# A change to a kernel

A Trainium2 kernel in raw Bass. Each change is traced through the code before it is run; then its result is given, and at the end why.

## The inputs

From the reference program:

~~~python
kernel_name = 'mk_adaln_d2_jaxref_r4_621a87'
~~~

The reference program's inputs, by name, type and shape:

~~~text
L0_attn_x: float32 [4, 1024, 256]
L0_attn_W_in: float32 [256, 1024]
L0_attn_conv_w: float32 [512, 4]
L0_attn_conv_b: float32 [512]
L0_attn_W_x: float32 [512, 33]
L0_attn_dt_w: float32 [512]
L0_attn_dt_b: float32 [512]
L0_attn_A_log: float32 [512, 16]
L0_attn_D: float32 [512]
L0_attn_W_out: float32 [512, 256]
L0_ffn_Wr: float32 [256, 8]
L0_ffn_W1: float32 [8, 256, 384]
L0_ffn_W2: float32 [8, 384, 256]
L0_ffn_W3: float32 [8, 256, 384]
L0_c: float32 [4, 256]
L0_wmod: float32 [256, 1536]
L1_attn_Wqkv: float32 [3072, 256]
L1_attn_Wo: float32 [256, 1024]
L1_ffn_gate_w: float32 [16, 256]
L1_ffn_w1: float32 [16, 256, 512]
L1_ffn_w2: float32 [16, 512, 256]
L1_c: float32 [4, 256]
L1_wmod: float32 [256, 1536]
~~~

## The kernel

This version passes the check below. Parts that the changes do not touch are left out, as marked.

~~~python
from contextlib import ExitStack
import numpy as np
import concourse.bass as bass
from concourse import mybir
ALU = mybir.AluOpType
ACT = mybir.ActivationFunctionType
F32 = mybir.dt.float32
U32, I32 = mybir.dt.uint32, mybir.dt.int32
AX_X = mybir.AxisListType.X
P = 128
B, T, E = 4, 1024, 256
TILES = B * T // P
TPB = T // P
KE = E // P
# ... lines 15 to 17 left out
CH = 512
CPB = T // CH
CT = CH // P
# ... lines 21 to 30 left out
HEADS, DH = 8, 128
# ... lines 32 to 93 left out
def phase_mamba(nc, d, sh):
    with ExitStack() as ctx:
        sb = lambda name, shape: ctx.enter_context(nc.sbuf_tensor(name, shape, F32))
        ps = lambda name, shape: ctx.enter_context(nc.psum_tensor(name, shape, F32))
        sem = ctx.enter_context(Semaphores(nc, "ss_"))
        CHUNKS, HALVES, GH = B * CPB, MD // 2, NS // 2
        HS, GS = 2 * NS, 4
# ... lines 101 to 132 left out
        mod_rows = own_h[0:6 * B].rearrange("p n m t -> p (n m t)")[:, 0:2 * E].rearrange("p (l e) -> p l e", l=2)
# ... lines 134 to 143 left out
        S = {n: sem(n) for n in names}
        b_loaded = [sem(f"b_loaded{i}") for i in range(RING_B)]
        c_loaded = [sem(f"c_loaded{i}") for i in range(RING_C)]
        x_in = [sem(f"x_in{i}") for i in range(6)]
# ... lines 148 to 255 left out
        def _(pe):
# ... lines 257 to 340 left out
            def sum_states(c, k):
# ... lines 342 to 348 left out
                last = k % HS >= HS - 2
# ... lines 350 to 359 left out
            def out_product(c, pair):
# ... lines 361 to 369 left out
                mm.then_inc(S["out_done"], 1)
# ... lines 371 to 407 left out
        def _(act):
# ... lines 409 to 428 left out
            def take_main(c, m):
# ... lines 430 to 436 left out
                if c % CPB == 0:
                    nc.scalar.copy(tail[:, m, :], proj_ps[m % 2][:, CH - DC + 1:]).then_inc(S["head_set"], 1)
# ... lines 439 to 449 left out
            def take_z(c, m):
# ... lines 451 to 455 left out
                nc.scalar.copy(gate_of(c, m // 2)[:, m % 2, :], proj_ps[m % 2][:]).then_inc(S["z_copied"], 1)
# ... lines 457 to 460 left out
            def copy_bc(c):
# ... lines 462 to 464 left out
                nc.scalar.copy(bc_sb[0:2 * NS, :], proj_ps[0][0:2 * NS, :]).then_inc(S["bc_copied"], 1)
# ... lines 466 to 499 left out
            def keep_own(c, hf, g):
                first = hf * HS + g * GS
                act.wait_ge(S["scanned"], scans_to(c, first + GS - 1))
                nc.scalar.copy(state[:, first:first + GS], own_h[:].rearrange("p n m t -> p (n m) t")[:, :, CH - 1]).then_inc(S["own_kept"], 1)
            def take_y(c, m):
                hf, par = m // 2, m % 2
                act.wait_ge(S["summed"], ((c * HALVES + hf) * NV + NV - 1) * GS + 2 + par + 1)
                if par == 0:
                    act.wait_ge(S["dbx_ready"], groups_to(c, hf, GH - 1))
                nc.scalar.copy(u[:, c % 2, m, :], y_ps[par][:]).then_inc(S["y_taken"], 1)
            def take_out(c, pair):
                tile = c * CT + 2 * pair
                act.wait_ge(S["out_done"], c * 2 + pair + 1)
                nc.scalar.copy(sh.x[:, tile:tile + 2, :], proj_ps[pair][:].rearrange("p (i e) -> p i e", i=2)).then_inc(S["out_added"], 1)
# ... lines 514 to 649 left out
        def _(dve):
# ... lines 651 to 698 left out
            def copy_mod():
                dve.wait_ge(S["turned_mod"], 1)
                nc.vector.tensor_copy(mod_rows, rows_ps).then_inc(S["mod_copied"], 1)
# ... lines 702 to 723 left out
            def keep_state(c, s):
                dve.wait_ge(S["scanned"], scans_to(c, s))
                nc.vector.tensor_copy(state[:, s:s + 1], da_ps[s % RING_DA][:, CH - 1:CH]).then_inc(S["states_kept"], 1)
            def output(c, s):
                at, v = c * GC + s // GS, hc_at(c, s)
                if c % CPB == 0:
                    dve.wait_ge(S["states_kept"], hc_at(c // CPB, s) + 1)
                else:
                    dve.wait_ge(S["scanned"], scans_to(c, s))
                if v >= RING_H:
                    dve.wait_ge(S["summed"], v + 1 - RING_H)
                if s % GS == 0:
                    dve.wait_ge(c_loaded[at % RING_C], 16 * (at // RING_C + 1))
                nc.vector.tensor_tensor(hc[:, v % RING_H, :], da_ps[s % RING_DA][:], c_all[:, at % RING_C, s % GS // 2, :],
                                        ALU.mult).then_inc(S["hc_ready"], 1)
# ... lines 739 to 743 left out
            dve.wait_ge(x_in[0], 16)
# ... lines 745 to 758 left out
            dve.wait_ge(x_in[1], 16)
# ... lines 760 to 768 left out
            for b in range(1, B):
                dve.wait_ge(x_in[1 + b], 16)
# ... lines 771 to 792 left out
def phase_route(nc, d, sh):
    NE = EXPERTS0
    RT = 4
    with ExitStack() as ctx:
        sb = lambda name, shape, dt=F32: ctx.enter_context(nc.sbuf_tensor(f"rt_{name}", shape, dt))
        ps = lambda name, shape: ctx.enter_context(nc.psum_tensor(f"rt_{name}", shape, F32))
        sem = ctx.enter_context(Semaphores(nc, "rt_"))
        gate_w = sb("gate_w", [P, KE, NE])
        half = sb("half", [P, 4, E])
# ... lines 802 to 822 left out
        before = sb("before", [P, NE, TILES])
# ... lines 824 to 836 left out
        (mods_in, gate_in, var_ready, std_ready, chain, half_ready, row_ready, row_turned, turn_copied, logits_done,
         logits_copied, consts_ready, score_ready, masks_ready, ranked, gap_ready, exp_ready, meta_ready, meta_stored, lane_hot, block_hot, block_set, held_done,
         pool_chain) = (
            sem(n) for n in ("mods_in gate_in var_ready std_ready chain half_ready row_ready row_turned turn_copied logits_done "
# ... lines 841 to 845 left out
        def _(sp):
            load_mods(sp, d, sh, 0, 1, mods_in)
            sp.dma_start(gate_w[:], d["L0_ffn_Wr"].rearrange("(k p) n -> p k n", p=P)).then_inc(gate_in, 16)
            with sp.Fori(0, B) as b:
                for th in range(CPB):
                    sp.wait_ge(row_ready, b * TPB + (th + 1) * CT + 4)
# ... lines 852 to 886 left out
        def _(act):
            act.wait_ge(var_ready, 1)
            nc.scalar.activation(sh.var[:], sh.var[:], ACT.Sqrt).then_inc(std_ready, 1)
            with act.Fori(0, B) as b:
                for j in range(TPB):
                    act.wait_ge(row_turned, b * TPB + j + 1 + TPB)
                    act.wait_ge(logits_done, b * TPB + j + 1)
                    nc.scalar.copy(h_tr[:, j % RT], turned[j % RT][:]).then_inc(turn_copied, 1)
                act.wait_ge(logits_done, b * TPB + TPB + RT)
                nc.scalar.copy(logits[:, bass.ds(b * TPB, TPB), :], logit_ps[:]).then_inc(logits_copied, 1)
# ... lines 897 to 901 left out
        def _(pe):
# ... lines 903 to 905 left out
            pe.sem_inc(row_ready, 4)
# ... lines 907 to 909 left out
            pe.wait_ge(gate_in, 16)
            with pe.Fori(0, B) as b:
                def turn(j):
                    pe.wait_ge(row_ready, b * TPB + j + 5)
                    pe.wait_ge(turn_copied, b * TPB + j + 1)
                    for k in range(KE):
                        last = nc.tensor.transpose(turned[j % RT][:, k, :], row8[:, j, k * P:(k + 1) * P], sh.ident[:])
                    last.then_inc(row_turned, 1)
                def product(j):
# ... lines 919 to 921 left out
                    for k in range(KE):
                        last = nc.tensor.matmul(logit_ps[:, j, :], h_tr[:, j % RT, k, :], gate_w[:, k, :],
                                                start=(k == 0), stop=(k == KE - 1))
                    last.then_inc(logits_done, 1)
# ... lines 926 to 934 left out
            for b in range(B):
                pe.wait_ge(lane_hot, b + 1)
                pe.wait_ge(block_set, b + 1)
                for k in range(2):
                    for j in range(TPB):
                        last = nc.tensor.matmul(held_ps[:], hot_lane[:, b % 2, k, j, :], hot_block[:, b % 2, k, j, :],
                                                start=(b == 0 and k == 0 and j == 0), stop=(b == B - 1 and k == 1 and j == TPB - 1))
                last.then_inc(held_done, 1)
        @block.vector
        def _(dve):
# ... lines 945 to 967 left out
            nc.vector.tensor_tensor(sh.weight[:, 1], top[:, 1], top[:, 0], ALU.subtract).then_inc(gap_ready, 1)
# ... lines 969 to 973 left out
            nc.vector.tensor_tensor(meta[:, :, 1], sh.weight[:, 0], meta[:, :, 2], ALU.subtract).then_inc(meta_ready, 1)
# ... lines 975 to 1014 left out
def phase_experts0(nc, d, sh):
    U = 4
    with ExitStack() as ctx:
        sb = lambda name, shape: ctx.enter_context(nc.sbuf_tensor(f"e0_{name}", shape, F32))
        ps = lambda name, shape: ctx.enter_context(nc.psum_tensor(f"e0_{name}", shape, F32))
# ... lines 1020 to 1025 left out
        pt = sb("pt", [P, 2, MH0, P])
# ... lines 1027 to 1032 left out
        x_in = [sem(f"x_in{i}") for i in range(U)]
# ... lines 1034 to 1050 left out
        def _(sp):
            sp.dma_start(sh.w_qkv[:], d["wqkvT"].rearrange("(k p) (h c f) -> p k h c f", p=P, h=HEADS, c=3)).then_inc(sh.att_w_in, 16)
        @block.gpsimd
        def _(pool):
            def gather(j):
# ... lines 1056 to 1058 left out
                nc.gpsimd.indirect_dma_start(out=xs[:, j % U, :], out_offset=None, in_=d["rows0"],
                                             in_offset=bass.IndirectOffsetOnAxis(ap=sh.gather_i[:, j:j + 1], axis=0)).then_inc(x_in[j % U], 16)
# ... lines 1061 to 1069 left out
            pool.wait_ge(sh.x_stored, 16 * B * CPB)
# ... lines 1071 to 1078 left out
        def _(pe):
            def turn_x(j, r, q):
                pe.wait_ge(x_in[r], q * 16 + 16)
                if not early(j, 1):
                    pe.wait_ge(x_copied, j)
                for k in range(KE):
                    last = nc.tensor.transpose(x_ps[:, k, :], xs[:, r, k * P:(k + 1) * P], sh.ident[:])
                last.then_inc(x_turned, 1)
            def hidden(j, r):
# ... lines 1088 to 1091 left out
                for i, out_ps in ((0, h_ps), (1, g_ps)):
                    for k in range(KE):
                        last = nc.tensor.matmul(out_ps[r % 2][:], xt[:, r % 2, k, :], w13[:, e, i, k, :],
                                                start=(k == 0), stop=(k == KE - 1))
                last.then_inc(h_done, 1)
            def turn_p(j, r):
# ... lines 1098 to 1100 left out
                for m in range(MH0):
                    last = nc.tensor.transpose(p_ps[:, m, :], prod[:, r % 2, m * P:(m + 1) * P], sh.ident[:])
                last.then_inc(p_turned, 1)
            def output(j, r):
                e = nc.tensor.value_load(sh.owner_i[0:1, bass.ds(j, 1)], min_val=0, max_val=EXPERTS0 - 1)
                pe.wait_ge(p_copied, j + 1)
                if not early(j, 1):
                    pe.wait_ge(y_copied, j)
                for m in range(MH0):
                    last = nc.tensor.matmul(y_ps[:], pt[:, r % 2, m, :], w2[:, e, m, :], start=(m == 0), stop=(m == MH0 - 1))
                last.then_inc(y_done, 1)
# ... lines 1112 to 1126 left out
        def _(act):
            def copy_x(j, r):
# ... lines 1129 to 1131 left out
                nc.scalar.copy(xt[:, r % 2], x_ps[:]).then_inc(x_copied, 1)
# ... lines 1133 to 1144 left out
        def _(dve):
            def copy_p(j, r):
# ... lines 1147 to 1149 left out
                nc.vector.tensor_copy(pt[:, r % 2], p_ps[:]).then_inc(p_copied, 1)
# ... lines 1151 to 1155 left out
            def read_weight(j, r, q):
                dve.wait_ge(x_in[r], q * 16 + 16)
# ... lines 1158 to 1187 left out
            for b in range(1, B):
                nc.vector.tensor_tensor(sh.mods[:, 1, b, :], sh.mods[:, 2, b, :], sh.mods[:, 2, b - 1, :], ALU.subtract).then_inc(steps_set, 1)
# ... lines 1190 to 1194 left out
def phase_experts1(nc, d, sh):
    S1 = CAP1 // P
    HALF = CAP1 // 2
    with ExitStack() as ctx:
        sb = lambda name, shape: ctx.enter_context(nc.sbuf_tensor(f"e1_{name}", shape, F32))
        ps = lambda name, shape: ctx.enter_context(nc.psum_tensor(f"e1_{name}", shape, F32))
# ... lines 1201 to 1215 left out
        w1_in, w2_in, x_in = ([sem(f"{n}{i}") for i in range(2)] for n in ("w1_in", "w2_in", "x_in"))
# ... lines 1217 to 1232 left out
        def _(sp):
            sp.dma_start(sh.mods[:, 2], d["mod_rows"][1, 5].partition_broadcast(P)).then_inc(mods_in, 16)
            def load(e, r, q):
# ... lines 1236 to 1238 left out
                sp.dma_start(xs[:, r], d["slots1"][bass.ds(e * CAP1, CAP1), :].rearrange("(t p) f -> p t f", p=P)).then_inc(x_in[r], 16)
# ... lines 1240 to 1265 left out
        def _(pe):
            def turn_x(e, r, q, t):
                if t == 0:
                    pe.wait_ge(x_in[r], q * 16 + 16)
                if not early(e, 1) or t >= 2:
                    pe.wait_ge(x_copied, e * S1 + t - 1)
                for k in range(KE):
                    last = nc.tensor.transpose(x_ps[(r + t) % 2][:, k, :], xs[:, r, t, k * P:(k + 1) * P], sh.ident[:])
                last.then_inc(x_turned, 1)
            def hidden(e, r, q):
                pe.wait_ge(x_copied, (e + 1) * S1)
                pe.wait_ge(w1_in[r], q * 16 + 16)
                for n in range(NH):
# ... lines 1279 to 1281 left out
                    for k in range(KE):
                        last = nc.tensor.matmul(h_ps[n % 4][:], w1[:, r, k, m * P:(m + 1) * P],
                                                xt[:, k, part * HALF:(part + 1) * HALF], start=(k == 0), stop=(k == KE - 1))
                    last.then_inc(h_done, 1)
            def output(e, r, q, t):
                if t == 0:
                    pe.wait_ge(h_act, (e + 1) * NH)
                    pe.wait_ge(w2_in[r], q * 16 + 16)
                if not early(e, 1) or t >= 2:
                    pe.wait_ge(y_copied, e * S1 + t - 1)
                for m in range(MF1):
                    last = nc.tensor.matmul(y_ps[(r + t) % 2][:], hid[:, m, t * P:(t + 1) * P], w2[:, r, m, :],
                                            start=(m == 0), stop=(m == MF1 - 1))
                last.then_inc(y_done, 1)
            def body(e, r, q):
                hidden(e, r, q)
                for t in range(S1):
                    if exists(e + 1):
                        turn_x(e + 1, 1 - r, q + r, t)
                    output(e, r, q, t)
# ... lines 1302 to 1315 left out
        def _(dve):
# ... lines 1317 to 1322 left out
            def read_meta(e, r, q):
                meta = lambda n: xs[:, r, :, E + n]
                dve.wait_ge(x_in[r], q * 16 + 16)
# ... lines 1326 to 1334 left out
                for b in range(1, B):
                    nc.vector.tensor_scalar(later[:, r, b - 1], meta(0), float(b * T), None, ALU.is_gt)
                dve.wait_ge(meta_chain, e * META_OPS + 4)
                nc.vector.scalar_tensor_tensor(out=row_i[:, r], in0=row[:], scalar=-1.0, in1=meta(0), op0=ALU.add, op1=ALU.add).then_inc(rows_set, 1)
            def gate_rows(e, r, b):
                before = sh.mods[:, 2, 0, :]
                for t in range(S1):
# ... lines 1342 to 1344 left out
                    nc.vector.scalar_tensor_tensor(out=gate_row[:, t, :], in0=sh.mods[:, 1, b, :], scalar=later[:, r, b - 1, t:t + 1], in1=before,
# ... lines 1346 to 1363 left out
            for b in range(1, B):
                nc.vector.tensor_tensor(sh.mods[:, 1, b, :], sh.mods[:, 2, b, :], sh.mods[:, 2, b - 1, :], ALU.subtract).then_inc(steps_set, 1)
# ... lines 1366 to 1371 left out
def phase_attention(nc, d, sh):
    R = 2
    SCALE = float(1.0 / np.sqrt(np.float32(DH)))
    N = HEADS * TPB
# ... lines 1376 to 1381 stand in the diff
        sem = ctx.enter_context(Semaphores(nc, "at_"))
        w_qkv = sh.w_qkv
        w_o = sb("w_o", [P, HEADS, E])
        pos = sb("pos", [P, T])
        rows = sb("rows", [P, 4, E])
        hidden_pos = sb("later", [P, P])
        h_b = sb("h_b", [P, CPB, KE, CH])
# ... lines 1389 to 1405 stand in the diff
        tri, ones = sb("tri", [P, P]), sb("ones", [P, P])
        chances, cand, rank, both, iota_e, scores = (sb(n, [P, TPB, NE]) for n in "chances cand rank both iota_e scores".split())
        mask = sb("mask", [P, 2, TPB, NE])
        run_on, plus, before = (sb(n, [P, NE, TPB]) for n in "run_on plus before".split())
        so_far, offs, spare = sb("so_far", [P, NE]), sb("offs", [P, NE]), sb("spare", [P, 1])
# ... lines 1411 to 1425 stand in the diff
        NORM, TURN, COPY = N - 11, N - 8, N - 7
        def batches(eng, body):
            body(0, True, False)
# ... lines 1429 to 1432 left out
        def _(sp):
            for th in range(CPB):
                at = slice(th * CT, (th + 1) * CT)
# ... lines 1436 to 1455 stand in the diff
            nc.gpsimd.memset(hidden_pos[:], 0.0).then_inc(S["later_set"], 1)
            pool.wait_ge(S["later_set"], 1)
            nc.gpsimd.affine_select(out=hidden_pos[:], in_=hidden_pos[:], compare_op=ALU.is_ge, fill=-3e38, base=0,
# ... lines 1459 to 1468 left out
            for dst, pattern, base, step in ((iota_e, [[0, TPB], [1, NE]], 0, 0), (offs, [[CAP1, NE]], 0, 0), (spare, [[0, 1]], NE * CAP1, 1),
                                             (token, [[P, TILES]], 1, 1)):
                nc.gpsimd.iota(dst[:], pattern=pattern, base=base, channel_multiplier=step,
# ... lines 1472 to 1486 left out
        def bank(n):
            return s_ps[n // 2 % 2][:, (n % 2) * CH:(n % 2 + 1) * CH]
# ... lines 1489 to 1491 left out
        def _(pe):
            for name in ("qk_done", "qk_ready", "out_added", "pv_done", "attn_ready", "copied0", "copied1", "h_copied"):
# ... lines 1494 to 1497 left out
            def turn_rows(nb, j):
                pe.wait_ge(S["row_ready"], nb * TPB + j + 1)
                pe.wait_ge(S["h_copied"], nb * TPB + j + 1)
                if j == 0:
                    pe.wait_ge(S["qk_ready"], nb * (HEADS * PIECES) + 1)
                for k in range(KE):
                    last = nc.tensor.transpose(qk_ps[:, k * P:(k + 1) * P], rows[:, j % 4, k * P:(k + 1) * P], sh.ident[:])
                last.then_inc(S["row_turned"], 1)
            def turn_pair(rb, pair):
                pe.wait_ge(S["r_row_ready"], rb * TPB + 2 * pair + 2)
                for j in range(2):
                    for k in range(KE):
                        last = nc.tensor.transpose(qk_ps[:, (j * KE + k) * P:(j * KE + k + 1) * P], r_rows[:, 2 * pair + j, k * P:(k + 1) * P],
                                                   sh.ident[:])
                last.then_inc(S["r_turned_done"], 1)
            def logits(rb, pair):
                pe.wait_ge(S["r_turn_copied"], rb * PAIRS + pair + 1)
                for j in range(2):
                    for k in range(KE):
                        last = nc.tensor.matmul(qk_ps[:, j * NE:(j + 1) * NE], r_turned[:, j, k, :], gate_w[:, k, :],
                                                start=(k == 0), stop=(k == KE - 1))
                last.then_inc(S["logits_done"], 1)
            def count_before(rb):
                pe.wait_ge(S["masks_ready"], rb + 1)
# ... lines 1522 to 1528 stand in the diff
            def batch(b, first_batch, last_batch):
                def project(h, i):
                    out = piece_bank(h, i)
                    if h > 0:
                        pe.wait_ge(S["qk_ready"], b * (HEADS * PIECES) + h * PIECES + i + 1)
                    elif i >= 4:
                        pe.wait_ge(S["qk_ready"], b * (HEADS * PIECES) + i - 2)
                    if i < 4:
                        for k in range(KE):
                            last = nc.tensor.matmul(out, w_qkv[:, k, h, i // 2, :], h_b[:, i % 2, k, :], start=(k == 0), stop=(k == KE - 1))
                    else:
                        for t in range(CT):
                            at = slice(t * P, (t + 1) * P)
                            for k in range(KE):
                                last = nc.tensor.matmul(out[:, at], h_b[:, i % 2, k, at], w_qkv[:, k, h, 2, :], start=(k == 0), stop=(k == KE - 1))
                    last.then_inc(S["qk_done"], 1)
                def score(n):
                    h, i = n // TPB, n % TPB
                    if i == 0:
                        pe.wait_ge(S["qk_ready"], b * (HEADS * PIECES) + h * PIECES + (4 if h else PIECES) + 1)
                    if n >= 2:
                        pe.wait_ge(S["exp_done"], b * N + n - 1)
                    for part in range(i // CT + 1):
                        end = min((i + 1) * P, (part + 1) * CH)
                        last = nc.tensor.matmul(s_ps[n % 2][:, part * CH:end], qk[:, h % 2, 0, i * P:(i + 1) * P],
                                                qk[:, h % 2, 1, part * CH:end], start=True, stop=True)
                    last.then_inc(S["scored"], 1)
                def turn(n):
                    i = n % TPB
                    pe.wait_ge(S["normed"], b * N + n + 1)
                    for half in range(i // CT + 1):
                        pe.wait_ge(S[f"copied{half}"], (b * N + n + 1) if half == 0 else (b * (N // 2) + n // TPB * CT + i - CT + 1))
# ... lines 1561 to 1577 stand in the diff
                    for h in range(HEADS):
                        last = nc.tensor.matmul(bank(t)[:, 0:E], attn[:, h, t * P:(t + 1) * P], w_o[:, h, :],
                                                start=(h == 0), stop=(h == HEADS - 1))
                    last.then_inc(S["out_done"], 1)
                pe.wait_ge(S["h_copied"], b * TPB + TPB + 1)
# ... lines 1583 to 1589 stand in the diff
                        pe.wait_ge(S["chances_ready"], (b - 1) * PAIRS + R_PAIR.index(n - 1) + 1)
                    if not first_batch and n - 1 == RANK:
                        pe.wait_ge(S["rank_taken"], b)
                    if n < N and n % TPB in PROJECT and n // TPB + 1 < HEADS:
                        project(n // TPB + 1, PROJECT.index(n % TPB))
                    if 2 <= n < N + 2:
                        turn(n - 2)
                    if not first_batch and (n in R_PAIR or n == RANK):
                        pe.wait_ge(S["qk_ready"], b * (HEADS * PIECES) + (n // TPB + 1) * PIECES + (3 if n % TPB else 0) + 1)
                        if n == RANK:
                            count_before(b - 1)
                        else:
# ... lines 1602 to 1613 stand in the diff
                if pair:
                    pe.wait_ge(S["chances_ready"], (B - 1) * PAIRS + pair)
                turn_pair(B - 1, pair)
# ... lines 1617 to 1620 left out
        def _(act):
# ... lines 1622 to 1625 left out
            def copy_pair(rb, pair):
                act.wait_ge(S["r_turned_done"], rb * PAIRS + pair + 1)
                nc.scalar.copy(r_turned, qk_ps[:].rearrange("p (j k t) -> p j k t", j=2, k=KE)).then_inc(S["r_turn_copied"], 1)
# ... lines 1629 to 1632 left out
            def copy_rows(nb, j):
                act.wait_ge(S["row_turned"], nb * TPB + j + 5)
                if j == 0:
                    act.wait_ge(S["qk_done"], nb * (HEADS * PIECES) + 1)
                nc.scalar.copy(h_b[:, j // CT, :, (j % CT) * P:(j % CT + 1) * P],
# ... lines 1638 to 1641 left out
            def batch(b, first_batch, last_batch):
                def exponential(n):
                    i = n % TPB
                    act.wait_ge(S["bias_ready"], b * N + n + 1)
                    if n >= 3:
                        act.wait_ge(S[f"turned{(n - 3) % TPB // CT}"],
                                    (b * N + n - 2) if (n - 3) % TPB < CT else (b * (N // 2) + (n - 3) // TPB * CT + (n - 3) % TPB - CT + 1))
                    nc.scalar.activation(probs[:, n % 3, 0:(i + 1) * P], s_ps[n % 2][:, 0:(i + 1) * P], ACT.Exp,
                                         bias=small[:, n % 4, 1:2], scale=SCALE, accum_out=small[:, n % 4, 2:3]).then_inc(S["exp_done"], 1)
                def copy_turned(n):
                    i = n % TPB
# ... lines 1653 to 1661 stand in the diff
                    if not last_batch and COPY <= n < COPY + TPB:
                        copy_rows(b + 1, n - COPY)
                    if n >= 2:
# ... lines 1665 to 1667 left out
                    if n < N:
                        exponential(n)
                    if n == ROOT:
# ... lines 1671 to 1680 left out
        def _(dve):
            STATS_OPS = 6
            def stats(nb, j):
# ... lines 1684 to 1686 left out
                else:
                    dve.wait_ge(S["x_in"], nb * 32)
                nc.vector.tensor_tensor(sh.x[:, tile, :], sh.x[:, tile, :], more[:, j, :], ALU.add).then_inc(S["summed"], 1)
                dve.wait_ge(S["summed"], tile + 1)
                nc.vector.bn_stats(sh.stats[:, tile, :], sh.x[:, tile, :]).then_inc(S["stats_in"], 1)
            def variance(nb, which=""):
# ... lines 1693 to 1703 left out
                link(nc.vector.tensor_tensor(dif, stat(1), stat(4), ALU.subtract))
# ... lines 1705 to 1709 left out
                at = bass.ds(nb * TPB, TPB)
                dve.wait_ge(S[f"std{which}_ready"], nb + 1)
                nc.vector.reciprocal(sh.rstd[:, at], sh.var[:, at]).then_inc(S[f"rstd{which}_ready"], 1)
# ... lines 1713 to 1725 stand in the diff
                link_count[0] += 1
                ins.then_inc(S["pick_chain"], 1)
                dve.wait_ge(S["pick_chain"], rb * ROUTE_OPS + link_count[0])
# ... lines 1729 to 1746 left out
            def take_ranks(rb):
# ... lines 1748 to 1756 left out
                linked(rb, v.tensor_tensor(before[:], before[:], of_tile, ALU.subtract))
                v.tensor_tensor(rank[:], in_tile, before[:].rearrange("p e t -> p t e"), ALU.add).then_inc(S["rank_taken"], 1)
            def slots(rb):
# ... lines 1760 to 1767 left out
                linked(rb, v.scalar_tensor_tensor(out=slot[:], in0=slot[:], scalar=spare[:, 0:1], in1=valid[:], op0=ALU.subtract, op1=ALU.mult))
# ... lines 1769 to 1771 left out
            def weights(rb):
# ... lines 1773 to 1781 left out
                linked(rb, v.tensor_tensor(meta(1), meta(1), meta(2), ALU.subtract))
            def normalise_rows(nb, j):
# ... lines 1784 to 1787 left out
                nc.vector.scalar_tensor_tensor(out=rows[:, j % 4, :], in0=sh.x[:, tile, :], scalar=sh.mean[:, bass.ds(tile, 1)],
                                               in1=sh.mods[:, 1, nb, :], op0=ALU.subtract, op1=ALU.mult).then_inc(S["half_ready"], 1)
                dve.wait_ge(S["half_ready"], tile + 1)
                nc.vector.scalar_tensor_tensor(out=rows[:, j % 4, :], in0=rows[:, j % 4, :], scalar=sh.rstd[:, bass.ds(tile, 1)],
                                               in1=sh.mods[:, 0, nb, :], op0=ALU.mult, op1=ALU.add).then_inc(S["row_ready"], 1)
            for j in range(TPB):
                stats(0, j)
            variance(0)
            invert(0)
            dve.wait_ge(S["mods_in"], 16)
# ... lines 1798 to 1804 stand in the diff
                def take_piece(h, i):
                    dve.wait_ge(S["qk_done"], b * (HEADS * PIECES) + h * PIECES + i + 2)
                    if i == 0 and h >= 2:
                        dve.wait_ge(S["scored"], b * N + (h - 1) * TPB)
                    if i < 4:
# ... lines 1810 to 1816 stand in the diff
                    i = n % TPB
                    diagonal = s_ps[n % 2][:, i * P:(i + 1) * P]
                    dve.wait_ge(S["scored"], b * N + n + 1)
                    nc.vector.tensor_tensor(diagonal, diagonal, hidden_pos[:], ALU.add).then_inc(S["masked"], 1)
                    dve.wait_ge(S["masked"], b * N + n + 1)
                    nc.vector.reduce_max(small[:, n % 4, 0:1], s_ps[n % 2][:, 0:(i + 1) * P], AX_X).then_inc(S["max_taken"], 1)
                    dve.wait_ge(S["max_taken"], b * N + n + 1)
                    nc.vector.tensor_scalar(small[:, n % 4, 1:2], small[:, n % 4, 0:1], -SCALE, None, ALU.mult).then_inc(S["bias_ready"], 1)
                def normalise(n):
                    i = n % TPB
                    dve.wait_ge(S["exp_done"], b * N + n + 1)
                    nc.vector.reciprocal(small[:, n % 4, 3:4], small[:, n % 4, 2:3]).then_inc(S["inverted"], 1)
# ... lines 1829 to 1843 stand in the diff
                        if n == VAR:
                            variance(b + 1)
                        if n == INVERT:
                            invert(b + 1)
                    if not first_batch:
                        if n == VAR:
                            variance(b - 1, "2")
                        if n == INVERT:
# ... lines 1852 to 1861 left out
                    if n < N:
                        maximum(n)
                    if 1 <= n <= N:
                        normalise(n - 1)
                    if n < N and n % TPB in PROJECT and n // TPB + 1 < HEADS:
# ... lines 1867 to 1872 stand in the diff
                    nc.vector.tensor_tensor(sh.x[:, tile, :], sh.x[:, tile, :], gated[:, t % 2, :], ALU.add).then_inc(S["chain"], 1)
                    dve.wait_ge(S["chain"], tile + 1)
                    nc.vector.bn_stats(sh.stats[:, tile, :], sh.x[:, tile, :]).then_inc(S["stats2_in"], 1)
# ... lines 1876 to 1885 left out
def program(nc, d):
    sh = Shared()
    with ExitStack() as ctx:
        sb = lambda name, shape, dt=F32: ctx.enter_context(nc.sbuf_tensor(name, shape, dt))
        sh.x = sb("x", [P, TILES, E])
        sh.mods = sb("mods", [P, 3, B, E])
        sh.ident = sb("ident", [P, P])
        sh.stats = sb("stats", [P, TILES, 6])
        sh.mean, sh.var, sh.rstd, sh.dif = (sb(name, [P, TILES]) for name in ("mean", "var", "rstd", "dif"))
        sh.slot_of = sb("slot_of", [P, 2, TILES], U32)
        sh.weight = sb("weight", [P, 2, TILES])
        with ExitStack() as first_block:
# ... lines 1898 to 1906 left out
            sh.x_stored = ctx.enter_context(Semaphores(nc, "xo_"))("stored")
            phase_mamba(nc, d, sh)
        sh.w_qkv = sb("w_qkv", [P, KE, HEADS, 3, DH])
        sh.att_w_in = ctx.enter_context(Semaphores(nc, "aw_"))("loaded")
# ... lines 1911 to 1924 left out
_SCRATCH = {
    "mod_rows": [2, 6, B, E],
    "bc_rows": [B * CPB, 2 * NS, CH],
    "rows0": [B * T, ROW],
    "sums0": [B * T + P, E],
    "more0": [B * T + P, E],
    "slots1": [SLOTS1, ROW],
}
def lay_out(inputs):
# ... lines 1934 to 1939 left out
    arrays["wqkvT"] = np.ascontiguousarray(get("L1_attn_Wqkv").T)
    arrays["woT"] = np.ascontiguousarray(get("L1_attn_Wo").T)
    arrays["gate_wT"] = np.ascontiguousarray(get("L1_ffn_gate_w").T)
    arrays["posT"] = positions()
    return arrays
def positions():
    t = np.arange(T, dtype=np.float32)[:, None]
    div = np.exp(np.arange(0, DH, 2, dtype=np.float32) * np.float32(-np.log(10000.0) / DH))
    angle = t * div
    return np.ascontiguousarray(np.stack([np.sin(angle), np.cos(angle)], axis=-1).reshape(T, DH).T)
# ... lines 1950 to 1955 left out
def kernel(**inputs):
# ... lines 1957 to 1961 left out
    return run_bass_kernel_spmd(nc, [arrays], core_ids=[0]).results[0]["out"][:B * T].reshape(B, T, E)
~~~

## The check

Each version is built for the chip and then run in the instruction-level simulator with its race detector on. The run must end, and the outputs must be finite and agree with the reference within bounds. A version can fail by a data race, a semaphore race, a deadlock, NaN or inf, wrong values, a read of memory that it has not written, or a refusal by the build. The simulator fills memory that was never written with NaN and refuses most reads of bytes that still belong to an earlier tile.

## Change 1, to the kernel above

~~~diff
--- before.py
+++ after.py
@@ -1376,6 +1376,7 @@
     PROJECT = (1, 2, 3, 5, 6, 7)
     PAIRS, NE = TPB // 2, EXPERTS1
     PIECES = 3 * CPB
+    EARLY_OUT = 2
     with ExitStack() as ctx:
         sb = lambda name, shape: ctx.enter_context(nc.sbuf_tensor(f"at_{name}", shape, F32))
         ps = lambda name, shape: ctx.enter_context(nc.psum_tensor(f"at_{name}", shape, F32))
@@ -1389,17 +1390,16 @@
         v = sb("v", [P, 2, TPB, DH])
         qk = sb("qk", [P, 2, 2, T])
         probs = sb("probs", [P, 3, T])
-        pt = sb("pt", [P, 2, TPB, P])
+        pt = [sb(f"pt{half}", [P, CT * (half + 1), CH]) for half in range(2)]
         attn = sb("attn", [P, HEADS, T])
         small = sb("small", [P, 4, 4])
         gated = sb("gated", [P, 2, E])
-        more = sb("more", [P, TPB, E])
+        more = attn[:, HEADS - 2:, :].rearrange("p h (j e) -> p (h j) e", e=E)
         r_turned = gated[:].rearrange("p j (k t) -> p j k t", k=KE)
         s_ps = [ps(f"s_ps{i}", [P, T]) for i in range(2)]
         pt_ps = [ps(f"pt_ps{i}", [P, CT, P]) for i in range(2)]
-        o_ps = ps("o_ps", [P, P])
+        o_ps = ps("o_ps", [P, CH])
         qk_ps = ps("qk_ps", [P, CH])
-        mods2 = sb("mods2", [P, 2, B, E])
         r_rows = sb("r_rows", [P, TPB, ROW])
         token = sb("token", [P, TILES])
         gate_w = sb("gate_w", [P, KE, NE])
@@ -1411,15 +1411,15 @@
         top, slot, valid = (sb(n, [P, 2, TPB]) for n in "top slot valid".split())
         idx, wsum = sb("idx", [P, 2, TPB]), sb("wsum", [P, TPB])
         x_first = [sem(f"x_first{th}") for th in range(CPB)]
-        names = ("x_in summed route_in stats2_in stats2_chain var2_ready std2_ready rstd2_ready r_half_ready r_row_ready r_turned_done "
+        names = ("x_in summed route_in gate_in stats2_in stats2_chain var2_ready std2_ready rstd2_ready r_half_ready r_row_ready r_turned_done "
                  "r_turn_copied logits_done chances_ready pick_chain masks_ready ranked rank_taken consts_ready slots_ready scattered rows_left "
                  "mods_in pos_in w_o_in stats_in stats_chain var_ready std_ready rstd_ready half_ready row_ready row_turned "
                  "h_copied later_set qk_done qk_ready scored masked max_taken bias_ready exp_done inverted "
                  "x_stored normed turned0 turned1 copied0 copied1 pv_done attn_ready out_done out_added chain").split()
         S = {n: sem(n) for n in names}
         block = ctx.enter_context(nc.Block())
-        ADD = tuple(1 + 3 * j for j in range(TPB))
-        VAR, ROOT, INVERT = ADD[-1] + 2, ADD[-1] + 4, ADD[-1] + 6
+        ADD = tuple(4 + 2 * j for j in range(TPB))
+        VAR, ROOT, INVERT = ADD[-1] + 6, ADD[-1] + 8, ADD[-1] + 10
         R_NORM, R_PAIR = tuple(INVERT + 1 + 2 * j for j in range(TPB)), tuple(N // 2 + 4 * p for p in range(PAIRS))
         PICK, RANK = (R_PAIR[-1] + 2, R_PAIR[-1] + 4), N - 12
         SLOTS = (RANK, RANK + 1, RANK + 2)
@@ -1436,20 +1436,30 @@
                 sp.dma_start(sh.x[:, at], d["sums0"][th * CH:(th + 1) * CH, :].rearrange("(j p) e -> p j e", p=P)).then_inc(x_first[th], 16)
                 sp.dma_start(more[:, at], d["more0"][th * CH:(th + 1) * CH, :].rearrange("(j p) e -> p j e", p=P)).then_inc(x_first[th], 16)
             load_mods(sp, d, sh, 1, 0, S["mods_in"])
-            sp.dma_start(mods2[:], d["mod_rows"][1, 3:5].partition_broadcast(P)).then_inc(S["route_in"], 16)
-            sp.dma_start(gate_w[:], d["gate_wT"].rearrange("(k p) n -> p k n", p=P)).then_inc(S["route_in"], 16)
+            sp.dma_start(gate_w[:], d["gate_wT"].rearrange("(k p) n -> p k n", p=P)).then_inc(S["gate_in"], 16)
             sp.dma_start(pos[:], d["posT"]).then_inc(S["pos_in"], 16)
             sp.dma_start(w_o[:], d["woT"].rearrange("(h p) e -> p h e", p=P)).then_inc(S["w_o_in"], 16)
+            def load_route_mods(rb):
+                sp.wait_ge(S["row_ready"], (rb + 1) * TPB)
+                sp.dma_start(sh.mods[:, 0:2, rb, :], d["mod_rows"][1, 3:5, rb].partition_broadcast(P)).then_inc(S["route_in"], 16)
+            def store_out(b):
+                sp.wait_ge(S["chain"], (b + 1) * TPB)
+                rows_out = d["out"][b * T:(b + 1) * T].rearrange("(j p) e -> p j e", p=P)
+                sp.dma_start(rows_out, sh.x[:, b * TPB:(b + 1) * TPB]).then_inc(S["x_stored"], 16)
             for b in range(1, B):
                 rows_in = d["sums0"][b * T:(b + 1) * T, :].rearrange("(j p) e -> p j e", p=P)
                 sp.dma_start(sh.x[:, b * TPB:(b + 1) * TPB], rows_in).then_inc(S["x_in"], 16)
                 sp.wait_ge(S["summed"], b * TPB)
-                sp.dma_start(more[:], d["more0"][b * T:(b + 1) * T, :].rearrange("(j p) e -> p j e", p=P)).then_inc(S["x_in"], 16)
+                if b > 1:
+                    sp.wait_ge(S["out_done"], (b - 1) * TPB)
+                sp.dma_start(more, d["more0"][b * T:(b + 1) * T, :].rearrange("(j p) e -> p j e", p=P)).then_inc(S["x_in"], 16)
                 sp.wait_ge(S["x_in"], b * 32)
-            for b in range(B):
-                sp.wait_ge(S["chain"], (b + 1) * TPB)
-                rows_out = d["out"][b * T:(b + 1) * T].rearrange("(j p) e -> p j e", p=P)
-                sp.dma_start(rows_out, sh.x[:, b * TPB:(b + 1) * TPB]).then_inc(S["x_stored"], 16)
+                load_route_mods(b - 1)
+                if b > 1:
+                    store_out(b - 2)
+            load_route_mods(B - 1)
+            store_out(B - 2)
+            store_out(B - 1)
             sp.wait_ge(S["x_stored"], 16 * B)
         @block.gpsimd
         def _(pool):
@@ -1522,7 +1532,7 @@
                 nc.tensor.matmul(qk_ps[:, 0:TPB * NE], tri[:], both[:], start=True, stop=True)
                 nc.tensor.matmul(qk_ps[:, TPB * NE:2 * TPB * NE], ones[:], both[:], start=True, stop=True).then_inc(S["ranked"], 1)
             pe.sem_inc(S["rows_left"], 1)
-            pe.wait_ge(S["route_in"], 32)
+            pe.wait_ge(S["gate_in"], 16)
             pe.wait_ge(S["consts_ready"], 10)
             for j in range(TPB):
                 turn_rows(0, j)
@@ -1561,17 +1571,19 @@
                         for j in range(half * CT, min(i + 1, (half + 1) * CT)):
                             last = nc.tensor.transpose(pt_ps[half][:, j % CT, :], probs[:, n % 3, j * P:(j + 1) * P], sh.ident[:])
                         last.then_inc(S[f"turned{half}"], 1)
-                def weigh(n):
-                    h, i = n // TPB, n % TPB
-                    pe.wait_ge(S["copied0"], b * N + n + 2)
-                    if i >= CT:
-                        pe.wait_ge(S["copied1"], b * (N // 2) + h * CT + i - CT + 2)
-                    pe.wait_ge(S["attn_ready"], b * N + n + 1)
-                    if i == 0:
-                        pe.wait_ge(S["qk_ready"], b * (HEADS * PIECES) + (h + 1) * PIECES + 1)
-                    for j in range(i + 1):
-                        last = nc.tensor.matmul(o_ps[:], v[:, h % 2, j, :], pt[:, n % 2, j, :], start=(j == 0), stop=(j == i))
-                    last.then_inc(S["pv_done"], 1)
+                def weigh(h, half, j):
+                    done = b * (2 * HEADS) + 2 * h + half
+                    if j == 0:
+                        pe.wait_ge(S["attn_ready"], done + 1)
+                        pe.wait_ge(S["copied0"], b * N + h * TPB + (half + 1) * CT + 1)
+                        if half == 0:
+                            pe.wait_ge(S["qk_ready"], b * (HEADS * PIECES) + (h + 1) * PIECES + 1)
+                    if j == CT:
+                        pe.wait_ge(S["copied1"], b * (N // 2) + (h + 1) * CT + 1)
+                    first = max(j - half * CT, 0) * P
+                    last = nc.tensor.matmul(o_ps[:, first:], v[:, h % 2, j, :], pt[half][:, j, first:], start=(j == 0), stop=(j == (half + 1) * CT - 1))
+                    if j == (half + 1) * CT - 1:
+                        last.then_inc(S["pv_done"], 1)
                 def output(t):
                     if t >= 4:
                         pe.wait_ge(S["out_added"], b * TPB + t - 2)
@@ -1583,7 +1595,7 @@
                 pe.wait_ge(S["out_added"], b * TPB + 1)
                 for i in range(PIECES):
                     project(0, i)
-                for n in range(N + 3):
+                for n in range(N + 2):
                     if n < N:
                         score(n)
                     if not first_batch and n - 1 in R_PAIR:
@@ -1602,12 +1614,27 @@
                             turn_pair(b - 1, R_PAIR.index(n))
                     if not last_batch and TURN <= n < TURN + TPB:
                         turn_rows(b + 1, n - TURN)
-                    if n >= 3:
-                        weigh(n - 3)
+                    if n >= CT + 2:
+                        h, step = (n - CT - 2) // TPB, (n - CT - 2) % TPB
+                        if step < CT:
+                            weigh(h, 0, step)
+                        elif n < N + 2:
+                            weigh(h, 1, 2 * (step - CT))
+                            weigh(h, 1, 2 * (step - CT) + 1)
                     if not first_batch and n in R_PAIR:
                         logits(b - 1, R_PAIR.index(n))
-                pe.wait_ge(S["attn_ready"], b * N + N + 1)
-                for t in range(TPB):
+                for t in range(EARLY_OUT):
+                    if t == 0:
+                        pe.wait_ge(S["exp_done"], b * N + N - 1)
+                        pe.wait_ge(S["attn_ready"], b * (2 * HEADS) + 2 * HEADS)
+                    output(t)
+                for j in range(TPB):
+                    weigh(HEADS - 1, 1, j)
+                for t in range(EARLY_OUT, TPB):
+                    if t == EARLY_OUT:
+                        pe.wait_ge(S["exp_done"], b * N + N)
+                    if t == CT:
+                        pe.wait_ge(S["attn_ready"], b * (2 * HEADS) + 2 * HEADS + 1)
                     output(t)
             batches(pe, batch)
             for pair in range(PAIRS):
@@ -1653,9 +1680,10 @@
                     for half in range(i // CT + 1):
                         m = min(i + 1, (half + 1) * CT) - half * CT
                         act.wait_ge(S[f"turned{half}"], (b * N + n + 1) if half == 0 else (b * (N // 2) + n // TPB * CT + i - CT + 1))
-                        if n >= 2 and half == 0:
-                            act.wait_ge(S["pv_done"], b * N + n)
-                        nc.scalar.copy(pt[:, n % 2, half * CT:half * CT + m, :], pt_ps[half][:, 0:m, :]).then_inc(S[f"copied{half}"], 1)
+                        if n >= TPB and i % CT == 0 and half == 0:
+                            act.wait_ge(S["pv_done"], b * (2 * HEADS) + n // CT)
+                        at = slice(i % CT * P, (i % CT + 1) * P)
+                        nc.scalar.copy(pt[i // CT][:, half * CT:half * CT + m, at], pt_ps[half][:, 0:m, :]).then_inc(S[f"copied{half}"], 1)
                 for n in range(N + 2):
                     if not first_batch and n - 1 in R_PAIR:
                         chance(b - 1, R_PAIR.index(n - 1))
@@ -1713,13 +1741,14 @@
             def route_row(rb, j):
                 tile = rb * TPB + j
                 if j == 0:
+                    dve.wait_ge(S["route_in"], rb * 16 + 16)
                     dve.wait_ge(S["rstd2_ready"], rb + 1)
                     dve.wait_ge(S["rows_left"], rb + 1)
                 nc.vector.scalar_tensor_tensor(out=r_rows[:, j, 0:E], in0=sh.x[:, tile, :], scalar=sh.mean[:, bass.ds(tile, 1)],
-                                               in1=mods2[:, 1, rb, :], op0=ALU.subtract, op1=ALU.mult).then_inc(S["r_half_ready"], 1)
+                                               in1=sh.mods[:, 1, rb, :], op0=ALU.subtract, op1=ALU.mult).then_inc(S["r_half_ready"], 1)
                 dve.wait_ge(S["r_half_ready"], tile + 1)
                 nc.vector.scalar_tensor_tensor(out=r_rows[:, j, 0:E], in0=r_rows[:, j, 0:E], scalar=sh.rstd[:, bass.ds(tile, 1)],
-                                               in1=mods2[:, 0, rb, :], op0=ALU.mult, op1=ALU.add).then_inc(S["r_row_ready"], 1)
+                                               in1=sh.mods[:, 0, rb, :], op0=ALU.mult, op1=ALU.add).then_inc(S["r_row_ready"], 1)
             ROUTE_OPS = 38
             link_count = [0]
             def linked(rb, ins):
@@ -1798,7 +1827,6 @@
             for j in range(TPB):
                 normalise_rows(0, j)
             dve.wait_ge(S["pos_in"], 16)
-            dve.wait_ge(S["route_in"], 32)
             dve.wait_ge(S["consts_ready"], 10)
             dve.wait_ge(S["later_set"], 2)
             def batch(b, first_batch, last_batch):
@@ -1810,7 +1838,7 @@
                         nc.vector.tensor_tensor(qk[:, h % 2, i // 2, (i % 2) * CH:(i % 2 + 1) * CH], piece_bank(h, i),
                                                 pos[:, (i % 2) * CH:(i % 2 + 1) * CH], ALU.add).then_inc(S["qk_ready"], 1)
                     else:
-                        dve.wait_ge(S["pv_done"], b * N + max(h - 1, 0) * TPB + 1)
+                        dve.wait_ge(S["pv_done"], b * (2 * HEADS) + max(h - 1, 0) * 2 + 1)
                         nc.vector.tensor_copy(v[:, h % 2, (i % 2) * CT:(i % 2 + 1) * CT, :],
                                               piece_bank(h, i).rearrange("p (t f) -> p t f", t=CT)).then_inc(S["qk_ready"], 1)
                 def maximum(n):
@@ -1829,15 +1857,14 @@
                     dve.wait_ge(S["inverted"], b * N + n + 1)
                     row = probs[:, n % 3, 0:(i + 1) * P]
                     nc.vector.tensor_scalar(row, row, small[:, n % 4, 3:4], None, ALU.mult).then_inc(S["normed"], 1)
-                def keep(n):
-                    h, i = n // TPB, n % TPB
-                    dve.wait_ge(S["pv_done"], b * N + n + 2)
-                    nc.vector.tensor_copy(attn[:, h, i * P:(i + 1) * P], o_ps[:]).then_inc(S["attn_ready"], 1)
+                def keep(h, half):
+                    dve.wait_ge(S["pv_done"], b * (2 * HEADS) + 2 * h + half + 2)
+                    nc.vector.tensor_copy(attn[:, h, half * CH:(half + 1) * CH], o_ps[:]).then_inc(S["attn_ready"], 1)
                 for i in range(PIECES):
                     take_piece(0, i)
-                for n in range(N + 4):
-                    if n >= 4:
-                        keep(n - 4)
+                for n in range(N + 3):
+                    if n >= 2 * CT + 2 and n % CT == 2:
+                        keep((n - 2 * CT - 2) // TPB, n // CT % 2)
                     if not last_batch:
                         if n in ADD:
                             stats(b + 1, ADD.index(n))
@@ -1867,6 +1894,8 @@
                         take_piece(n // TPB + 1, PROJECT.index(n % TPB))
                 for t in range(TPB):
                     tile = b * TPB + t
+                    if t == EARLY_OUT:
+                        keep(HEADS - 1, 1)
                     dve.wait_ge(S["out_done"], tile + 1)
                     nc.vector.tensor_tensor(gated[:, t % 2, :], bank(t)[:, 0:E], sh.mods[:, 2, b, :], ALU.mult).then_inc(S["out_added"], 1)
                     dve.wait_ge(S["out_added"], tile + 2)
~~~

### Trace

1. The diff in order.
 - `EARLY_OUT = 2` is added.
 - `pt` becomes two SBUF tensors, [P,4,512] and [P,8,512]. `more` becomes a view of `attn` heads 6 and 7. `o_ps` widens to 512 columns. `mods2` goes.
 - `gate_in` is split from `route_in`. `ADD`, `VAR`, `ROOT` and `INVERT` are recomputed.
 - SP: `load_route_mods` writes `sh.mods[:, 0:2, rb, :]`, `store_out` moves into the loop, and the `more` load gains an `out_done` wait.
 - PE: the wait becomes `gate_in`. `weigh(h, half, j)` replaces the per-row version, and two outputs come before the last weigh.
 - ACT: `copy_turned` writes `pt[i // CT]`, with a new `pv_done` wait.
 - DVE: `route_row` waits on `route_in`, `keep(h, half)` writes 512 columns, and the `pv_done` counts change.

2. Space. `pt` goes from 2·8·128·4 = 8192 bytes to 8192 + 16384, which adds 16384. `more` frees 8·256·4 = 8192 and `mods2` frees 2·4·256·4 = 8192. The SBUF net is 0. In PSUM, `s_ps` takes 4 banks, `pt_ps` 2, `o_ps` 2 KiB = 1 and `qk_ps` 1, which makes 8. Both fit.

3. View of `more`. `attn[:, 6:, :]` is [P,2,1024]. Splitting 1024 into 4·256 and merging gives [P,8,256], contiguous in each partition. Does a load land on `attn` data still in use?
 - For b=1 nothing has been kept yet, and `summed >= 8` covers the reads of batch 0's rows.
 - For b=2 the added `sp.wait_ge(S["out_done"], (b - 1) * TPB)` asks for 8, which is all of batch 0's output matmuls.
 - The reads by `stats` run at n = 4, 6, ..., 18. The first keep of head 6 is at n = 58 on the same engine, after the wait on `summed`.
 The alias holds.

4. Schedule. `ADD` ends at 18, so VAR=24, ROOT=26 and INVERT=28. The old values were 22+2, 22+4 and 22+6, which are the same numbers. `R_NORM` therefore stays at 29 to 43 and `R_PAIR` at 32, 36, 40, 44.

5. Weigh, contents. For half 0, j=0 to 3, the matmul covers columns from j·128. Copies write `pt[0][:, 0:i+1, i*128:...]`, so block j exists for queries i >= j, which is exactly what is read. For half 1, j=0 to 3 read all 512 columns and j=4 to 7 start at (j-4)·128, likewise written. The j=0 matmul has `start` and covers the whole bank, so every later one accumulates onto set bits. No unwritten byte is read.

6. Weigh, counts. `pv_done`, `attn_ready`, `copied0` and `copied1` are in the PE's starting list, and the waits agree with a base of 1.
 - First group: `attn_ready >= 1` and `copied0 >= 5`, i.e. rows 0 to 3.
 - (0,1): `attn_ready >= 2`, `copied0 >= 9`, then `copied1 >= 5`.
 - In the loop, n=6 to 9 run (0,0) and n=10 to 13 run (0,1) in pairs. n=62 to 65 run (7,0), and (7,1) follows the loop.
 - DVE keeps: n=10 gives (0,0), n=14 gives (0,1), n=18 gives (1,0), n=66 gives (7,0). Each group finished one PE step earlier.
 There is no cycle here.

7. Does the copy into `pt` overwrite a block that is being read? At n=8 ACT waits `pv_done >= 2`, so (0,0) is done. At n=12 it waits 3, so (0,1) is done by PE step 13, while ACT copies row 12 at its step 14. At rows 0 to 7 of a later batch there is no such wait, but `turned0` comes from PE transposes issued after the earlier weighs. The Trainium skill's TensorE page states that matmuls complete in program order, and a transpose is one of them. Closed.

8. `v` reuse. `take_piece(h, 4)` waits 16b + 2(h-1) + 1. For h=2 that is 3 in batch 0, so both groups of head 0 are done; PE does them by step 13 and DVE asks at step 14. For h=0 or 1 the wait is 16b + 1, all earlier batches. Closed.

9. Early outputs. t=0,1 use `s_ps[0]`, last read by exp(62); the wait is `exp_done >= 63`. t=2,3 use `s_ps[1]`, and the wait is 64. `attn_ready >= 16` means 15 keeps, through (7,0), which is enough for queries of half 0. From t=4 the wait is 17. DVE reaches `keep(7, 1)` after adding t=0,1, and PE issues (7,1) after outputs 0,1 without needing that keep. No deadlock.

10. SP order, for a hang.
 - b=1 ends with `load_route_mods(0)`, which waits `row_ready >= 8`.
 - b=2 waits `summed >= 16`, `out_done >= 8`, `x_in >= 64`, `row_ready >= 16` and `chain >= 8`. All but `x_in` come from batch 0, and `x_in` comes from SP's own loads.
 - b=3 asks likewise of batch 1.
 None of these is circular.

11. Overwrite of `sh.mods[:, 0:2, rb]`. Its readers for batch rb are the two operations of `normalise_rows`, the second of which raises `row_ready`. The wait for (rb+1)·8 covers both. The source `mod_rows[1, 3:5, rb]` is [2,E] and keeps the old order, 0 added and 1 multiplied. Closed.

12. `route_in` is now raised four times by 16, once per `load_route_mods`. DVE waits `rb * 16 + 16` in `route_row`. Can the first wait, 16, be met by another transfer than rb=0's?
 - That wait runs in batch 1 at n = 29.
 - SP issues the rb=1 transfer after `out_done >= 8` (end of batch 0), `x_in >= 64` (its own loads), and `row_ready >= 16` (batch 0, n from 53). Nothing SP waits for follows DVE's wait on `route_in`, and SP itself never waits on `route_in`.
 - So transfers 0 and 1 can both be outstanding when DVE asks for 16.
 The Trainium skill's DMA page says that completion is not in order per issuing engine, and that two transfers in flight on one semaphore can let the count pass before the earlier one has landed. It asks for one semaphore per in-flight slot.

13. Does any other chain order transfer 0's completion before transfer 1's issue? `x_in >= 64` speaks of the x and `more` loads only, and no other wait names `route_in`. By contrast, the `x_in` stream closes each pair with `sp.wait_ge(S["x_in"], b * 32)` before the next raise. The same gap recurs: rb=2 is issued after the end of batch 1, while the wait for 32 comes in batch 2 at n = 29. This does not close.

14. `x_stored` has four raises but only one wait, for the full 64, so it is safe. `gate_in` has one raise and one wait, and PE is the only printed reader of `gate_w`.

15. Weighing. The data paths, counts and banks close. The one fault left is `route_in`: a wait for 16 that the increment of transfer 0 or of transfer 1 can meet, with nothing ordering the two. In time, transfer 0 would land long before, so values would be right; a detector that goes by order rather than by timing would report it as a semaphore race. The remaining doubt is whether the detector treats transfers on one queue as ordered.

Verdict before the run: it fails with a semaphore race (chance of passing: 30 in 100).

### Result

The version failed with a semaphore race.

~~~text
SemaphoreRace: DVE (I-20318) waits for semaphore $106 at_route_in >= 48, which can be met by SP (I-11333) (incremented it to 48) and also by SP (I-11337) (incremented it to 64): on hardware the wait may pass after either.
~~~

## Trying a fix

Steps 12 and 13 pointed at `route_in`, though not at this pair: the DVE wait for `at_route_in >= 48` is `route_row` with rb=2, I-11333 is the rb=2 transfer reaching 48, and I-11337 the rb=3 transfer reaching 64, with no completion wait between them.

~~~diff
--- before.py
+++ after.py
@@ -1442,4 +1442,6 @@
             def load_route_mods(rb):
                 sp.wait_ge(S["row_ready"], (rb + 1) * TPB)
+                if rb > 0:
+                    sp.wait_ge(S["route_in"], rb * 16)
                 sp.dma_start(sh.mods[:, 0:2, rb, :], d["mod_rows"][1, 3:5, rb].partition_broadcast(P)).then_inc(S["route_in"], 16)
             def store_out(b):
~~~

SP now issues transfer rb only after `route_in` holds rb * 16, so each later increment is ordered after those that every DVE wait counted. The awaited transfer was already issued by SP itself and depends on no later SP step, so no cycle arises. No space or count changes. The remaining risk is a second fault hidden by the first, in the new `pt`, `attn` or output hand-offs, though their recounted waits hold. Chance of passing: 88 in 100.

The patched version passed the check.

The run confirms that the added SP wait removes the reported race and that no other fault showed; the patched version was not run on a chip. It is a cure: each transfer after the first is issued only once `route_in` has counted all earlier ones. What it gives up is having two route transfers in flight together. The single run does not show that rb=1 and rb=2 needed the wait.

## Why change 1 failed

The deciding rule is the Trainium skill's DMA page: completion is not in order per issuing engine, and two in-flight DMAs on one semaphore can fill each other's count. The replaced code loaded `mods2` once and waited for 32, the full total of two transfers.

On a chip the page allows DVE to read stale `sh.mods[:, 0:2, 2]`, though that transfer is issued early in batch 2 and DVE asks for it only in batch 3, so it has more than a batch to land; not run.

The trace in hindsight. Steps 12 and 13 decided it: several `route_in` transfers outstanding and a partial wait. The pair named differs. Step 15 says "a wait for 16 that the increment of transfer 0 or of transfer 1 can meet"; the reported pair is transfers 2 and 3. Step 13 extended the gap only to the wait for 32.

The message does not say why 16 and 32 went unreported. Likely the checker takes the intervening `x_in` waits (64 and 96) as ordering those pairs, since none lies between transfers 2 and 3. The DMA page lends this some support: a completion increment lands only after every earlier write of its SDMA engine, so the full count of a later load that runs on all 16 engines would cover the earlier transfer. Step 13's dismissal of `x_in >= 64` as speaking of the x and `more` loads only is therefore doubtful. The patched version waits at every rb above 0, so its pass does not settle the point.

Step 15's doubt about one queue is settled for the reported pair: it was not accepted as ordered. The recounted schedule and counts in steps 4 to 9 hold. The n=29 placement rests partly on a left-out call.

To carry over. When a one-time DMA load becomes a per-batch load on one semaphore, check for each partial wait whether the next transfer can be issued before something has waited for the earlier one's full count. Check the last trips separately, where the loop's other completion waits no longer stand in between.
